# A change to a kernel

A Trainium2 kernel in raw Bass. Each change is traced through the code before it is run; then its result is given, and at the end why.

## The inputs

The reference program's inputs, by name, type and shape:

~~~text
L0_attn_hidden_states: float32 [4, 2048, 256]
L0_attn_in_proj_w: float32 [1024, 256]
L0_attn_conv_w: float32 [512, 4]
L0_attn_conv_b: float32 [512]
L0_attn_x_proj_w: float32 [96, 512]
L0_attn_dt_proj_w: float32 [512, 64]
L0_attn_dt_proj_b: float32 [512]
L0_attn_A_log: float32 [512, 16]
L0_attn_D_param: float32 [512]
L0_attn_out_proj_w: float32 [256, 512]
L0_ffn_w1_w: float32 [1024, 256]
L0_ffn_w1_s: float32 [1024]
L0_ffn_w2_w: float32 [1024, 256]
L0_ffn_w2_s: float32 [1024]
L0_ffn_h1_w: float32 [1024, 1024]
L0_ffn_h1_s: float32 [1024]
L0_ffn_h2_w: float32 [1024, 1024]
L0_ffn_h2_s: float32 [1024]
L0_ffn_w3_w: float32 [256, 1024]
L0_ffn_w3_s: float32 [256]
~~~

## The kernel

This version passes the check below. Parts that the changes do not touch are left out, as marked.

~~~python
import concourse.bass as bass
from concourse import mybir
from contextlib import ExitStack
import numpy as np
F32 = mybir.dt.float32
F32R = mybir.dt.float32r
BF16 = mybir.dt.bfloat16
I32 = mybir.dt.int32
ALU = mybir.AluOpType
ACT = mybir.ActivationFunctionType
P = 128
BATCH, SEQ, DM = 4, 2048, 256
DI, NS, DTR, TAPS = 512, 16, 64, 4
DH = 1024
NT = 512
TILES_B = SEQ // NT
TILES = BATCH * TILES_B
KM, KI, KH = DM // P, DI // P, DH // P
SUB = NT // P
# ... lines 20 to 29 stand in the diff
class Tile:
    def __init__(self, b, tt):
        self.b, self.tt = b, tt
    def count(self, per_tile, n):
        return self.b * (self.OF_STEP * per_tile) + (self.tt * per_tile + n)
    def following(self):
        if self.tt + 1 < self.OF_STEP:
            return type(self)(self.b, self.tt + 1)
        return type(self)(self.b + 1, 0)
class SeqTile(Tile):
    OF_STEP = TILES_B
    def number(self):
        return self.b * TILES_B + self.tt if isinstance(self.b, int) else None
class PairTile(Tile):
    OF_STEP = 2
def exists(t):
    return t.number() is None or 0 <= t.number() < TILES
def is_first(t):
    return t.number() == 0
BEFORE = SeqTile(0, -1)
OPENING = SeqTile(0, 0)
# ... lines 51 to 67 stand in the diff
    for back in range(1, NG):
        if DECAY_BANK[(g - back) % NG] == DECAY_BANK[g]:
            return g - back
def at_group(t, n):
    return (t, n) if n < NG else (t.following(), n - NG)
def dt_places(t, i, offset):
    for c in range(KI):
        if i == (DT_SLOTS[c] + offset) % NG:
# ... lines 76 to 82 stand in the diff
            return ctx.enter_context(nc.sbuf_tensor(name, shape, dt))
        def sem(name):
            return sems.enter_context(nc.semaphore(name))
        w_in = sb("w_in", [P, KM, 2 * DI])
# ... lines 87 to 97 stand in the diff
        dpar = sb("dpar", [P, KI])
        a_neg = sb("a_neg", [P, NG])
        zeros = sb("zeros", [P, KI * (TAPS - 1)])
        xT_sb = sb("xT_sb", [P, KM, NT])
        x_nat = sb("x_nat", [P, SUB, DM])
        res = sb("res", [P, SUB, DM])
# ... lines 104 to 125 stand in the diff
        consts = sem("consts")
# ... lines 127 to 142 stand in the diff
        folded = sem("folded")
        y_sb, gated = sem("y_sb"), sem("gated")
# ... lines 145 to 170 stand in the diff
                sp.dma_start(xT_sb[:], xT[t.b, :, t.tt * NT:(t.tt + 1) * NT]
                             .rearrange("(k p) t -> p k t", p=P)).then_inc(xT_in, 16)
# ... lines 173 to 183 stand in the diff
                sp.wait_ge(z_mm, t.count(KI, KI))
# ... lines 185 to 208 stand in the diff
            with sp.Fori(0, BATCH - 1) as b:
                for tt in range(TILES_B):
                    tile(SeqTile(b, tt))
            for t in LAST_ROW:
                tile(t)
            sp.wait_ge(x1_out, 16 * TILES + 16)
        @block.tensor
# ... lines 216 to 231 stand in the diff
            def z_product(t, j, k):
# ... lines 233 to 241 stand in the diff
            def conv_product(t, j, k):
                if k == 0:
                    if j == 0:
                        pe.wait_ge(x_sb, t.count(KI, KI))
# ... lines 246 to 252 stand in the diff
                    last.then_inc(conv_mm, 1)
# ... lines 254 to 332 stand in the diff
                        if exists(now):
                            step_sizes(now, c)
                    if exists(nxt.following()):
                        early(nxt.following(), i)
# ... lines 337 to 344 stand in the diff
                    tile(SeqTile(b, tt))
            for t in LAST_ROW:
                tile(t)
        @block.scalar
        def _(act):
# ... lines 350 to 354 left out
            act.sem_inc(decay, DECAY0)
            def front(t, i):
                par = t.tt % 2
# ... lines 358 to 365 stand in the diff
                if i == SILU_Z_SLOT:
                    act.wait_ge(z_sb, t.count(KI, KI))
                    act.activation(uz[par][:, KI:], uz[par][:, KI:], ACT.Silu).then_inc(silu_z, 1)
                    act.preload_act_table_set(EXP_LN)
                elif i == SILU_U_SLOT:
                    act.wait_ge(conv_sb, t.count(KI, KI))
                    act.activation(uz[par][:, 0:KI], uz[par][:, 0:KI], ACT.Silu).then_inc(silu_u, 1)
# ... lines 373 to 405 stand in the diff
                        if not is_first(t):
                            act.wait_ge(conv_mm, SeqTile(t.b, -1).count(KI, KI))
                        act.activation(xb[:, :, 0:TAPS - 1],
                                       zeros[:].rearrange("p (k w) -> p k w", k=KI),
                                       ACT.Copy).then_inc(halo, 1)
                    else:
                        act.wait_ge(conv_mm, SeqTile(t.b, t.tt - 1).count(KI, KI))
                        act.wait_ge(x_sb, SeqTile(t.b, t.tt - 1).count(KI, KI))
                        act.activation(xb[:, :, 0:TAPS - 1], xb[:, :, NT:NT + TAPS - 1],
                                       ACT.Copy).then_inc(halo, 1)
                for j in range(KI):
# ... lines 417 to 435 stand in the diff
                    act.activation(var4[:], mv[:, :, 1:2].rearrange("p a b -> p (a b)"), ACT.Ln,
                                   bias=eps_col[:]).then_inc(ln_act, 1)
                    act.wait_ge(ln_act, t.count(2, 1))
                    act.activation(y4[:], var4[:], ACT.Exp, scale=-0.5).then_inc(ln_act, 1)
                elif i == 11:
                    act.wait_ge(ln_pool, t.count(N_NEWTON, N_NEWTON))
                    for s in range(SUB):
                        act.activation(res[:, s, :], res[:, s, :], ACT.Identity, scale=y4[:, s:s + 1],
                                       bias=nb4[:, s:s + 1]).then_inc(ln_out, 1)
            for i in range(X_SLOTS[0], X_SLOTS[-1] + 2):
                early(OPENING, i)
# ... lines 447 to 460 stand in the diff
                        front(nxt, i)
                    for step in (1, 2, 3):
                        for now, c in dt_places(t, i, step):
# ... lines 464 to 474 left out
                norm(PAST, i)
        @block.gpsimd
# ... lines 477 to 496 stand in the diff
                    pool.tensor_tensor(sp_w[k][:], sp_r[k][:], uz[t.tt % 2][:, c, :], ALU.mult).then_inc(du, 1)
            def gate(t, c):
                pool.wait_ge(y_sb, t.count(KI, c + 1 + 1))
                pool.wait_ge(silu_z, t.count(1, 1))
                zs = uz[t.tt % 2]
                pool.tensor_tensor(zs[:, KI + c, :], zs[:, c, :], zs[:, KI + c, :], ALU.mult).then_inc(gated, 1)
            def norm(t):
                def done(n):
# ... lines 505 to 520 left out
                done(6)
                pool.tensor_scalar(nb4[:], nb4[:], -1.0, 0.0, ALU.mult, ALU.add).then_inc(ln_pool, 1)
# ... lines 523 to 541 stand in the diff
                    tile(SeqTile(b, tt))
            for t in LAST_ROW:
                tile(t)
            norm(PAST)
# ... lines 546 to 552 stand in the diff
            last.then_inc(consts, 1)
# ... lines 554 to 580 stand in the diff
                if step == 4:
                    dve.wait_ge(sp_act, t.count(4 * KI, 4 * c + 4))
                    dve.scalar_tensor_tensor(out=p_dt[:], in0=sp_w[k][:], scalar=-1.0, in1=p_dt[:],
# ... lines 584 to 594 stand in the diff
                dve.wait_ge(out_mm, t.count(SUB, s + 1))
                if s == 0:
# ... lines 597 to 599 left out
            def norm(t, i):
# ... lines 601 to 607 stand in the diff
                    dve.sem_inc(waited, 1)
                    for s in range(SUB):
                        dve.bn_aggr(mv[:, s, :], stats[:, s, :]).then_inc(ln_dve, 1)
# ... lines 611 to 632 stand in the diff
                            dve.wait_ge(x1_out, t.count(16, 16))
                        residual(t, SUM_SLOTS.index(i))
# ... lines 635 to 659 left out
def ffn_stage(nc, sems, ctx, split, branch, weights, x1, scales, s3, ident, out):
# ... lines 661 to 663 left out
    def sb(name, shape, dt=F32):
        return ctx.enter_context(nc.sbuf_tensor(tag + name, shape, dt))
    def sem(name):
        return sems.enter_context(nc.semaphore(tag + name))
# ... lines 668 to 672 left out
    res = sb("res", [P, SUB, DM])
# ... lines 674 to 679 left out
    bank = [ctx.enter_context(nc.psum_tensor(f"{tag}bank{i}", [P, NT], F32)) for i in range(8)]
# ... lines 681 to 685 left out
    silu, gate, gelu = sem("silu"), sem("gate"), sem("gelu")
# ... lines 687 to 689 left out
    waited = sem("waited")
# ... lines 691 to 693 left out
    def exists(t):
        return not isinstance(t.b, int) or t.b < STEPS
# ... lines 696 to 944 left out
def round_weights(nc, sems, ctx, a, flag):
# ... lines 946 to 950 left out
    with ExitStack() as own:
# ... lines 952 to 957 left out
        ones_set, rounded, took, counted, summed, checked = (
            sems.enter_context(nc.semaphore(s)) for s in
            ("ones_set", "w_rounded", "w_took", "w_counted", "w_summed", "w_checked"))
        with nc.Block() as block:
# ... lines 962 to 990 left out
            def _(pe):
                pe.wait_ge(ones_set, 1)
                for i in range(n):
                    pe.wait_ge(took, i + 1)
                    first_col = 0
                    while first_col < cols[i]:
                        width = min(NT, cols[i] - first_col)
                        last = pe.matmul(total[:, 0:width], ones[:], lost[i % 2][:, first_col:first_col + width],
# ... lines 999 to 1003 left out
def load_float32_weights(nc, sems, ctx, a, branch):
    weights = ctx.enter_context(nc.sbuf_tensor("weights_f32", [P, W_COLS], F32))
    loaded = sems.enter_context(nc.semaphore("weights_f32_in"))
    with nc.Block() as block:
        @block.sync
        def _(sp):
# ... lines 1010 to 1016 left out
            branch(sp, body)
    return weights
# ... lines 1019 to 1025 stand in the diff
        def when(value):
            def branch(eng, body):
# ... lines 1028 to 1031 left out
        with ExitStack() as ctx:
            weights = round_weights(nc, sems, ctx, a, flag)
            ffn_stage(nc, sems, ctx, True, when(1), weights, x1_rows, scales, a["s3"], a["ident"], out_rows)
        with ExitStack() as ctx:
# ... lines 1036 to 1067 stand in the diff
        "sh2": column(v["ffn_h2_s"]), "s3": np.broadcast_to(v["ffn_w3_s"], (P, DM)),
    }
# ... lines 1070 to 1073 left out
    x1 = nc.dram_tensor("x1", (BATCH, SEQ, DM), F32, kind="Internal").ap()
# ... lines 1075 to 1078 left out
~~~

## The check

Each version is built for the chip and then run in the instruction-level simulator with its race detector on. The run must end, and the outputs must be finite and agree with the reference within bounds. A version can fail by a data race, a semaphore race, a deadlock, NaN or inf, wrong values, a read of memory that it has not written, or a refusal by the build. The simulator fills memory that was never written with NaN and refuses most reads of bytes that still belong to an earlier tile.

## Change 1, to the kernel above

~~~diff
--- before.py
+++ after.py
@@ -20,10 +20,11 @@
 GD, GN = 32, 4
 QN = NS // GN
 JC = P // GD
-NK = KI * JC
-NG = NK * QN
-GC = JC * QN
-HSTEPS, DBSTEPS = 2, 2
+NK = KI * QN
+NG = NK * JC
+GC = QN * JC
+HSTEPS, DBSTEPS, HCSTEPS = 3, 2, 2
+QV = QN - 1
 EPS = 1e-5
 EXP_LN = "natural_log_exp_and_others"
 RSQRT_SEED = float(0x5F3759DF)
@@ -51,17 +52,22 @@
 SECOND = SeqTile(0, 1)
 LAST_ROW = [SeqTile(BATCH - 1, tt) for tt in range(TILES_B)]
 PAST = SeqTile(BATCH, 0)
-CONV_SLOTS = [i for i in range(KI * (TAPS + 1)) if i % (TAPS + 1) > 0]
-SILU_U_SLOT = 20
-XD_SLOTS = range(23, 23 + KI)
-ROWS = 2 * QN
-ROWS_SLOTS = range(28, 28 + ROWS)
-Z_SLOTS = range(36, 36 + KI * KM)
-X_SLOTS = range(49, 49 + KI * KM)
-DT_SLOTS = (28, 44, 60, 12)
-SILU_Z_SLOT = 56
-OUT_SLOTS = {57: ((0, 0, 2),), 58: ((1, 0, 2),), 59: ((0, 3, 3), (1, 3, 3)), 61: ((2, 0, 3),), 62: ((3, 0, 3),)}
-SUM_SLOTS = (59, 60, 62, 63)
+OFF = 24
+CONV_SLOTS = range(0, KI * TAPS)
+SILU_U_SLOT = 17
+XD_SLOTS = range(18, 18 + KI)
+DT_SLOTS = (26, 42, 58, 10)
+Z_SLOTS = range(29, 29 + KI * KM)
+ROWS_SLOTS = (38, 40, 42, 46, 50)
+ROWS = len(ROWS_SLOTS)
+X_SLOTS = (43, 44, 45, 45, 47, 48, 49, 49)
+ROWS_OF = (QN, QV, QN + 1, QN + 2, QN + 3)
+ROWS_BANK, X_BANK = (1, 0, 1, 0, 1), (0, 1, 1, 0)
+FOLD_AFTER = 10
+SKIP_AFTER, GATE_AFTER = GC - JC + FOLD_AFTER + 1, GC - JC + FOLD_AFTER + 3
+SILU_Z_SLOT = 53
+OUT_SLOTS = {50: ((0, 0, 2),), 51: ((1, 0, 2),), 52: ((0, 3, 3), (1, 3, 3)), 54: ((2, 0, 3),), 55: ((3, 0, 3),)}
+SUM_SLOTS = (53, 54, 56, 57)
 EXP_LEAD = 2
 DECAY_BANK = [g % 3 if g < NG - 1 else 1 for g in range(NG)]
 def decay_bank_before(g):
@@ -76,7 +82,7 @@
             wraps = DT_SLOTS[c] + offset >= NG
             yield (t if c == KI - 1 or wraps else t.following()), c
 def mamba_stage(nc, sems, xT, x, in_wT, conv_w, conv_b, xp_wT, dt_wT, dt_b, A_log, D_param, out_wT,
-                rep, fold, spread, ident, x1):
+                fold, spread, ident, x1):
     ctx = ExitStack()
     with ctx:
         def sb(name, shape, dt=F32):
@@ -87,11 +93,10 @@
         w_xp = sb("w_xp", [P, KI, DTR + 2 * NS])
         w_out = sb("w_out", [P, KI, DM])
         w_conv = sb("w_conv", [P, KI, TAPS, P])
-        rep_w = sb("rep_w", [P, P])
         fold_w = sb("fold_w", [P, GD])
-        w_rows = sb("w_rows", [DTR + 2 * NS, ROWS, P])
-        w_dt = w_rows[0:DTR, 0:KI, :].rearrange("p a m -> p (a m)")
-        spread_w = w_rows[DTR:DTR + 2 * NS]
+        w_dt = sb("w_dt", [DTR, DI])
+        w_spread = sb("w_spread", [P, 2 * QN, P], F32R)
+        spread_w = w_spread[DTR:P]
         taps = sb("taps", [P, KI, TAPS])
         cb = sb("cb", [P, KI])
         dtb = sb("dtb", [P, KI])
@@ -104,22 +109,24 @@
         xb = sb("xb", [P, KI, TAPS - 1 + NT])
         uz = [sb(f"uz{i}", [P, 2 * KI, NT]) for i in range(2)]
         d_bc = [sb(f"d_bc{i}", [P, JC, NT]) for i in range(2)]
-        b_rows = [sb(f"b_rows{i}", [P, QN, NT]) for i in range(2)]
-        c_rows = [sb(f"c_rows{i}", [P, QN, NT]) for i in range(2)]
-        sp_e = [sb(f"sp_e{i}", [P, NT]) for i in range(2)]
+        du_bc = [sb(f"du_bc{i}", [P, JC, NT]) for i in range(2)]
+        b_row = sb("b_row", [P, NT])
+        c_rows = sb("c_rows", [P, QN, NT])
+        sp_e = sb("sp_e", [P, NT])
         sp_w = [sb(f"sp_w{i}", [P, NT]) for i in range(2)]
         sp_r = [sb(f"sp_r{i}", [P, NT]) for i in range(2)]
-        db = sb("db", [P, DBSTEPS, QN, NT])
-        h = sb("h", [P, HSTEPS, QN, NT])
-        hc = sb("hc", [P, JC, QN, NT])
+        db = sb("db", [P, DBSTEPS, JC, NT])
+        h = sb("h", [P, HSTEPS, JC, NT])
+        hc = sb("hc", [P, HCSTEPS, JC, NT])
         state = sb("state", [P, NG])
         stats = sb("stats", [P, SUB, 6])
         mv = sb("mv", [P, SUB, 2])
         var4, y4, a4, nb4 = (sb(name, [P, SUB]) for name in ("var4", "y4", "a4", "nb4"))
         eps_col = sb("eps_col", [P, 1])
-        xd = sb("xd", [DTR + 2 * NS, NT])
+        xd = sb("xd", [DTR, NT])
+        bc = [sb(f"bc{i}", [P, NT], F32R) for i in range(2)]
         bank = [ctx.enter_context(nc.psum_tensor(f"bank{i}", [P, NT], F32)) for i in range(8)]
-        p_mm, p_dt, p_du, p_y, decays = bank[0:2], bank[2], bank[3], bank[4], bank[5:8]
+        p_mm, p_dt, p_b, p_y, decays = bank[0:2], bank[2], bank[3], bank[4], bank[5:8]
         weights_in = sem("weights_in")
         zeroed = sem("zeroed")
         a_exp = sem("a_exp")
@@ -127,16 +134,17 @@
         xT_in, x_in, x1_out = sem("xT_in"), sem("x_in"), sem("x1_out")
         x_mm, z_mm, conv_mm, xd_mm, rows_mm, dt_mm, out_mm = (
             sem(s) for s in ("x_mm", "z_mm", "conv_mm", "xd_mm", "rows_mm", "dt_mm", "out_mm"))
-        x_sb, z_sb, conv_sb, xd_sb, rows_sb, dt_sb, out_sb = (
-            sem(s) for s in ("x_sb", "z_sb", "conv_sb", "xd_sb", "rows_sb", "dt_sb", "out_sb"))
+        x_sb, z_sb, conv_sb, xd_sb, xd_lo, rows_sb, dt_sb, out_sb = (
+            sem(s) for s in ("x_sb", "z_sb", "conv_sb", "xd_sb", "xd_lo", "rows_sb", "dt_sb", "out_sb"))
         halo, silu_u, silu_z = sem("halo"), sem("silu_u"), sem("silu_z")
         sp_act = sem("sp_act")
         sp_dve = sem("sp_dve")
         delta, du = sem("delta"), sem("du")
         d_in = [sem("d_in0"), sem("d_in1")]
-        du_bc = sem("du_bc")
+        du_in = [sem("du_in0"), sem("du_in1")]
+        b_bc = sem("b_bc")
         decay = sem("decay")
-        dub = sem("dub")
+        db_dve, db_pool = sem("db_dve"), sem("db_pool")
         scanned = sem("scanned")
         saved = sem("saved")
         hc_done = sem("hc_done")
@@ -145,26 +153,25 @@
         ln_dve, ln_act, ln_pool, ln_out = sem("ln_dve"), sem("ln_act"), sem("ln_pool"), sem("ln_out")
         waited = sem("waited")
         N_NEWTON = 7
-        DECAY0, SCANNED0, SAVED0, HC0 = 32, 2 * QN, NK, HSTEPS
+        DECAY0, SCANNED0, SAVED0, HC0, FOLDED0, DVE0, POOL0, OUT0 = 2 * GC, 2 * JC, NK, QN, HCSTEPS, 2 * QV, 2, SUB + 1
         COPIES = 16 * JC * GN
         block = ctx.enter_context(nc.Block())
-        WEIGHTS = 13
+        WEIGHTS = 12
         @block.sync
         def _(sp):
             for dst, src in (
                 (w_in[:], in_wT.rearrange("(k p) e -> p k e", p=P)),
                 (w_xp[:], xp_wT.rearrange("(k p) e -> p k e", p=P)),
-                (w_dt, dt_wT),
+                (w_dt[:], dt_wT),
                 (w_out[:], out_wT.rearrange("(k p) e -> p k e", p=P)),
                 (taps[:], conv_w.rearrange("(k p) w -> p k w", p=P)),
                 (cb[:], conv_b),
                 (dtb[:], dt_b),
                 (dpar[:], D_param),
                 (a_neg[:], A_log),
-                (rep_w[:], rep),
                 (fold_w[:], fold),
-                (spread_w, spread),
-                (uz[1][:, 2, 0:P], ident),
+                (db[:, 0, 0:2, :].rearrange("p a t -> p (a t)")[DTR:P], spread),
+                (db[:, 1, 0, 0:P], ident),
             ):
                 sp.dma_start(dst, src).then_inc(weights_in, 16)
             def load_xT(t):
@@ -173,11 +180,24 @@
             def copy_d(t, c):
                 sp.wait_ge(delta, t.count(KI, c + 1))
                 sp.sem_inc(waited, 1)
-                sp.wait_ge(decay, t.count(NG, GC * (c - 2) + GC + DECAY0))
+                sp.wait_ge(decay, t.count(NG, GC * (c - 1) + DECAY0))
                 for j in range(JC):
                     for nn in range(GN):
                         sp.dma_start(d_bc[c % 2][nn * GD:(nn + 1) * GD, j, :],
                                      sp_r[c % 2][j * GD:(j + 1) * GD, :]).then_inc(d_in[c % 2], 16)
+            def copy_du(t, c):
+                sp.wait_ge(du, t.count(KI, c + 1))
+                sp.sem_inc(waited, 1)
+                sp.wait_ge(db_dve, t.count(KI * QV, QV * (c - 1) + DVE0))
+                sp.sem_inc(waited, 1)
+                sp.wait_ge(db_pool, t.count(KI, c - 1 + POOL0))
+                for j in range(JC):
+                    for nn in range(GN):
+                        sp.dma_start(du_bc[c % 2][nn * GD:(nn + 1) * GD, j, :],
+                                     sp_w[c % 2][j * GD:(j + 1) * GD, :]).then_inc(du_in[c % 2], 16)
+            def copies(t, c):
+                copy_d(t, c)
+                copy_du(t, c)
             def load_next(t):
                 sp.wait_ge(x_mm, t.count(KI, KI))
                 sp.sem_inc(waited, 1)
@@ -185,24 +205,24 @@
                 sp.sem_inc(waited, 1)
                 load_xT(t.following())
             load_xT(OPENING)
-            copy_d(OPENING, 0)
+            copies(OPENING, 0)
             load_next(OPENING)
-            for c in range(1, KI - 1):
-                copy_d(OPENING, c)
+            copies(OPENING, 1)
+            copies(OPENING, 2)
             def tile(t):
                 nxt = t.following()
                 rows = slice(t.tt * NT, (t.tt + 1) * NT)
-                sp.wait_ge(out_sb, t.count(SUB, 1))
+                sp.wait_ge(out_sb, t.count(SUB, OUT0))
                 sp.sem_inc(waited, 1)
                 sp.dma_start(x_nat[:], x[t.b, rows, :].rearrange("(s p) c -> p s c", p=P)).then_inc(x_in, 16)
-                copy_d(t, KI - 1)
+                copies(t, 3)
                 if exists(nxt):
-                    copy_d(nxt, 0)
+                    copies(nxt, 0)
                 if exists(nxt.following()):
                     load_next(nxt)
                 if exists(nxt):
-                    for c in range(1, KI - 1):
-                        copy_d(nxt, c)
+                    copies(nxt, 1)
+                    copies(nxt, 2)
                 sp.wait_ge(ln_out, t.count(SUB, 2 * SUB))
                 sp.sem_inc(waited, 1)
                 sp.dma_start(x1[t.b, rows, :].rearrange("(s p) c -> p s c", p=P), res[:]).then_inc(x1_out, 16)
@@ -216,16 +236,16 @@
         def _(pe):
             pe.wait_ge(weights_in, 16 * WEIGHTS)
             pe.wait_ge(consts, 2)
-            pe.sem_inc(folded, 1)
+            pe.sem_inc(folded, FOLDED0)
             def x_product(t, j, k):
                 if k == 0:
                     if j == 0:
                         pe.wait_ge(xT_in, t.count(16, 16))
-                    if j >= 2:
-                        pe.wait_ge(x_sb, t.count(KI, j - 1))
-                    elif not is_first(t):
-                        pe.wait_ge(z_sb, SeqTile(t.b, t.tt - 1).count(KI, j + 3))
-                last = pe.matmul(p_mm[j % 2][:], w_in[:, k, j * P:(j + 1) * P], xT_sb[:, k, :],
+                    if not is_first(t):
+                        pe.wait_ge(rows_sb, SeqTile(t.b, t.tt - 1).count(ROWS, (2, 3, 3, 4)[j]))
+                    if j == 2:
+                        pe.wait_ge(x_sb, t.count(KI, 2))
+                last = pe.matmul(p_mm[X_BANK[j]][:], w_in[:, k, j * P:(j + 1) * P], xT_sb[:, k, :],
                                  start=k == 0, stop=k == KM - 1)
                 if k == KM - 1:
                     last.then_inc(x_mm, 1)
@@ -233,9 +253,10 @@
                 if k == 0:
                     if j >= 2:
                         pe.wait_ge(z_sb, t.count(KI, j - 1))
-                    else:
-                        pe.wait_ge(rows_sb, t.count(ROWS, ROWS - 1 + j))
-                last = pe.matmul(p_mm[j % 2][:], w_in[:, k, DI + j * P:DI + (j + 1) * P], xT_sb[:, k, :],
+                    elif j == 1:
+                        pe.wait_ge(xd_sb, t.count(2, 2))
+                        pe.wait_ge(xd_lo, t.count(1, 1))
+                last = pe.matmul(p_mm[(1 + j) % 2][:], w_in[:, k, DI + j * P:DI + (j + 1) * P], xT_sb[:, k, :],
                                  start=k == 0, stop=k == KM - 1)
                 if k == KM - 1:
                     last.then_inc(z_mm, 1)
@@ -246,7 +267,7 @@
                     if j >= 2:
                         pe.wait_ge(conv_sb, t.count(KI, j - 1))
                     elif not is_first(t):
-                        pe.wait_ge(out_sb, SeqTile(t.b, t.tt - 1).count(SUB, 1))
+                        pe.wait_ge(out_sb, SeqTile(t.b, t.tt - 2).count(SUB, 3 + j + OUT0))
                 last = pe.matmul(p_mm[j % 2][:], w_conv[:, j, k, :], xb[:, j, k:k + NT],
                                  start=k == 0, stop=k == TAPS - 1)
                 if k == TAPS - 1:
@@ -254,79 +275,84 @@
             def front(t, i):
                 par = t.tt % 2
                 if i in CONV_SLOTS:
-                    conv_product(t, *divmod(CONV_SLOTS.index(i), TAPS))
-                elif i in Z_SLOTS:
-                    z_product(t, *divmod(Z_SLOTS.index(i), KM))
-                elif i in XD_SLOTS:
+                    conv_product(t, *divmod(i - CONV_SLOTS.start, TAPS))
+                if i in XD_SLOTS:
                     k = i - XD_SLOTS.start
                     if k == 0:
                         pe.wait_ge(conv_sb, t.count(KI, KI))
                         pe.wait_ge(silu_u, t.count(1, 1))
-                    last = pe.matmul(p_mm[1][0:DTR + 2 * NS, :], w_xp[:, k, :], uz[par][:, k, :],
+                    last = pe.matmul(p_mm[0][0:DTR + 2 * NS, :], w_xp[:, k, :], uz[par][:, k, :],
                                      start=k == 0, stop=k == KI - 1)
                     if k == KI - 1:
                         last.then_inc(xd_mm, 1)
-                elif i in ROWS_SLOTS:
-                    r = i - ROWS_SLOTS.start
-                    if r < 2:
-                        pe.wait_ge(xd_sb, t.count(1, 1))
-                    else:
-                        pe.wait_ge(rows_sb, t.count(ROWS, r - 1))
-                    pe.matmul(p_mm[r % 2][:], spread_w[:, r, :],
-                              xd[DTR:DTR + 2 * NS, :], start=True, stop=True).then_inc(rows_mm, 1)
+                if i in Z_SLOTS:
+                    z_product(t, *divmod(Z_SLOTS.index(i), KM))
+                if i in ROWS_SLOTS:
+                    rows(t, ROWS_SLOTS.index(i))
             def step_sizes(t, c):
-                pe.wait_ge(xd_sb, t.count(1, 1))
+                pe.wait_ge(xd_sb, t.count(2, 2))
                 if not (is_first(t) and c == 0):
                     pe.wait_ge(sp_dve, t.count(2 * KI, 2 * c))
-                pe.matmul(p_dt[:], w_dt[:, c * P:(c + 1) * P], xd[0:DTR, :],
-                          start=True, stop=True).then_inc(dt_mm, 1)
+                pe.matmul(p_dt[:], w_dt[:, c * P:(c + 1) * P], xd[:], start=True, stop=True).then_inc(dt_mm, 1)
+            def rows(t, r):
+                nxt = t.following()
+                if r < 2:
+                    pe.wait_ge(xd_lo, t.count(1, 1))
+                    pe.wait_ge(z_sb, t.count(KI, 3 + r))
+                else:
+                    pe.wait_ge(rows_sb, t.count(ROWS, 2 if r == 2 else r))
+                    if r > 2 and exists(nxt):
+                        pe.wait_ge(x_sb, nxt.count(KI, 1 if r == 3 else 3))
+                spread_rows(p_mm[ROWS_BANK[r]], t, ROWS_OF[r], rows_mm)
+            def spread_rows(dst, t, which, done):
+                pe.matmul(dst[:], spread_w[:, which, :], bc[t.tt % 2][DTR:P, :], start=True, stop=True).then_inc(done, 1)
             def early(t, i):
-                if i in X_SLOTS:
-                    x_product(t, *divmod(X_SLOTS.index(i), KM))
-            def spread_du(t, k):
-                c, j = divmod(k, JC)
-                if j == 0:
-                    pe.wait_ge(du, t.count(KI, c + 1))
-                pe.wait_ge(dub, t.count(NK, k + 1))
-                rows = slice(j * GD, (j + 1) * GD)
-                pe.matmul(p_du[:], rep_w[rows, :], sp_w[c % 2][rows, :], start=True, stop=True).then_inc(du_bc, 1)
-            def fold_chunk(t, c):
-                pe.wait_ge(y_sb, t.count(KI, c + 1))
-                pe.wait_ge(hc_done, t.count(NK, JC * (c + 1) + HC0))
-                for q in range(QN):
-                    for j in range(JC):
-                        last = pe.matmul(p_y[GD * j:GD * j + GD, :], fold_w[:], hc[:, j, q, :],
-                                         start=q == 0, stop=q == QN - 1, tile_position=(0, GD * j))
+                for use, slot in enumerate(X_SLOTS):
+                    if i == slot:
+                        x_product(t, *divmod(use, KM))
+            def spread_b(t, k):
+                c, q = divmod(k, QN)
+                if k == 0:
+                    pe.wait_ge(xd_lo, t.count(1, 1))
+                pe.wait_ge(db_dve, t.count(KI * QV, QV * c + q + DVE0))
+                spread_rows(p_b, t, q, b_bc)
+            def fold_step(t, k):
+                c, q = divmod(k, QN)
+                if q == 0:
+                    pe.wait_ge(y_sb, t.count(KI, c + 1))
+                pe.wait_ge(hc_done, t.count(NK, k + 1 + HC0))
+                for j in range(JC):
+                    last = pe.matmul(p_y[GD * j:GD * j + GD, :], fold_w[:], hc[:, k % HCSTEPS, j, :],
+                                     start=q == 0, stop=q == QN - 1, tile_position=(0, GD * j))
                 last.then_inc(folded, 1)
             def project(t, s, k_first, k_last):
                 pe.wait_ge(gated, t.count(KI, k_last + 1))
                 if k_first == 0:
-                    if s < 2:
-                        nxt = t.following()
-                        if exists(nxt.following()):
-                            pe.wait_ge(x_sb, nxt.following().count(KI, 3 + s))
-                        elif exists(nxt):
-                            pe.wait_ge(z_sb, nxt.count(KI, 3 + s))
-                        else:
-                            pe.wait_ge(out_sb, t.count(SUB, 1))
+                    nxt = t.following()
+                    if s >= 2:
+                        pe.wait_ge(out_sb, t.count(SUB, s - 1 + OUT0))
+                    elif not exists(nxt):
+                        pe.wait_ge(out_sb, t.count(SUB, OUT0))
+                    elif s == 0 and exists(nxt.following()):
+                        pe.wait_ge(x_sb, nxt.following().count(KI, KI))
                     else:
-                        pe.wait_ge(out_sb, t.count(SUB, s))
+                        pe.wait_ge(rows_sb, nxt.count(ROWS, ROWS - 1 + s))
                 zs = uz[t.tt % 2]
                 for k in range(k_first, k_last + 1):
                     last = pe.matmul(p_mm[s % 2][:, 0:DM], zs[:, KI + k, s * P:(s + 1) * P],
                                      w_out[:, k, :], start=k == 0, stop=k == KI - 1)
                 if k_last == KI - 1:
                     last.then_inc(out_mm, 1)
-            for i in X_SLOTS:
+            for i in range(X_SLOTS[0], X_SLOTS[-1] + 1):
                 early(OPENING, i)
             def tile(t):
                 nxt = t.following()
                 for i in range(NG):
-                    n = GC + i
-                    if n % QN == 1:
-                        now, g = at_group(t, n - 1 + 2 * QN)
-                        if exists(now):
-                            spread_du(now, g // QN)
+                    n = OFF + i
+                    if n % JC == 1:
+                        now, g = at_group(t, n - 1 + 2 * JC)
+                        if exists(now) and g // JC % QN < QV:
+                            spread_b(now, g // JC)
                     if exists(nxt):
                         front(nxt, i)
                     for now, c in dt_places(t, i, 0):
@@ -337,8 +363,10 @@
                     for part in OUT_SLOTS.get(i, ()):
                         if exists(t):
                             project(t, *part)
-                    if i % GC == 3 and exists(t):
-                        fold_chunk(t, i // GC)
+                    if n % JC == FOLD_AFTER % JC:
+                        now, g = at_group(t, n - FOLD_AFTER)
+                        if exists(now):
+                            fold_step(now, g // JC)
             tile(BEFORE)
             with pe.Fori(0, BATCH - 1) as b:
                 for tt in range(TILES_B):
@@ -358,8 +386,8 @@
                 for j in range(KI):
                     if i == Z_SLOTS[KM * j + KM - 1] + 1:
                         act.wait_ge(z_mm, t.count(KI, j + 1))
-                        act.activation(uz[par][:, KI + j, :], p_mm[j % 2][:], ACT.Copy).then_inc(z_sb, 1)
-                    if i == CONV_SLOTS[TAPS * j + TAPS - 1] + 1:
+                        act.activation(uz[par][:, KI + j, :], p_mm[(1 + j) % 2][:], ACT.Copy).then_inc(z_sb, 1)
+                    if i == CONV_SLOTS.start + TAPS * j + TAPS:
                         act.wait_ge(conv_mm, t.count(KI, j + 1))
                         act.activation(uz[par][:, j, :], p_mm[j % 2][:], ACT.Identity,
                                        bias=cb[:, j:j + 1]).then_inc(conv_sb, 1)
@@ -373,33 +401,42 @@
                     act.preload_act_table_set(EXP_LN)
                 elif i == XD_SLOTS.stop:
                     act.wait_ge(xd_mm, t.count(1, 1))
-                    act.activation(xd[:], p_mm[1][0:DTR + 2 * NS, :], ACT.Copy).then_inc(xd_sb, 1)
+                    act.activation(xd[:], p_mm[0][0:DTR, :], ACT.Copy).then_inc(xd_sb, 1)
+                    act.activation(bc[par][DTR:DTR + 2 * NS, :], p_mm[0][DTR:DTR + 2 * NS, :],
+                                   ACT.Copy).then_inc(xd_sb, 1)
                 elif i - 1 in ROWS_SLOTS:
-                    r = i - 1 - ROWS_SLOTS.start
+                    r = ROWS_SLOTS.index(i - 1)
                     act.wait_ge(rows_mm, t.count(ROWS, r + 1))
-                    act.activation((b_rows, c_rows)[r // QN][par][:, r % QN, :], p_mm[r % 2][:],
-                                   ACT.Copy).then_inc(rows_sb, 1)
+                    if r == 1:
+                        act.wait_ge(db_pool, t.count(KI, POOL0))
+                        dst = b_row[:]
+                    else:
+                        q = ROWS_OF[r] - QN
+                        act.wait_ge(hc_done, t.count(NK, q - QN + 1 + HC0))
+                        dst = c_rows[:, q, :]
+                    act.activation(dst, p_mm[ROWS_BANK[r]][:], ACT.Copy).then_inc(rows_sb, 1)
             def softplus(t, c, step):
                 k, x_ps = c % 2, p_dt
                 n = t.count(4 * KI, 4 * c)
                 if step == 1:
                     act.wait_ge(dt_mm, t.count(KI, c + 1))
-                    if not is_first(t) or c > 1:
-                        act.wait_ge(delta, t.count(KI, c - 1))
-                    act.activation(sp_e[k][:], x_ps[:], ACT.Abs, bias=dtb[:, c:c + 1]).then_inc(sp_act, 1)
+                    if not (is_first(t) and c == 0):
+                        act.wait_ge(delta, t.count(KI, c))
+                    act.activation(sp_e[:], x_ps[:], ACT.Abs, bias=dtb[:, c:c + 1]).then_inc(sp_act, 1)
                     act.wait_ge(sp_act, n + 1)
-                    act.activation(sp_e[k][:], sp_e[k][:], ACT.Exp, scale=-1.0).then_inc(sp_act, 1)
+                    act.activation(sp_e[:], sp_e[:], ACT.Exp, scale=-1.0).then_inc(sp_act, 1)
                 elif step == 2:
                     if not is_first(t) or c > 1:
-                        act.wait_ge(du_bc, t.count(NK, JC * (c - 1)))
                         act.wait_ge(d_in[k], t.count(2 * COPIES, COPIES * (c // 2)))
                         act.wait_ge(du, t.count(KI, c - 1))
                     act.activation(sp_r[k][:], x_ps[:], ACT.Relu, bias=dtb[:, c:c + 1]).then_inc(dt_sb, 1)
+                    if not is_first(t) or c > 1:
+                        act.wait_ge(du_in[k], t.count(2 * COPIES, COPIES * (c // 2)))
                     act.wait_ge(sp_act, n + 2)
-                    act.activation(sp_w[k][:], sp_e[k][:], ACT.Identity, bias=1.0).then_inc(sp_act, 1)
+                    act.activation(sp_w[k][:], sp_e[:], ACT.Identity, bias=1.0).then_inc(sp_act, 1)
                 elif step == 3:
                     act.wait_ge(dt_sb, t.count(KI, c + 1))
-                    act.activation(x_ps[:], sp_e[k][:], ACT.Ln, bias=1.0).then_inc(sp_act, 1)
+                    act.activation(x_ps[:], sp_e[:], ACT.Ln, bias=1.0).then_inc(sp_act, 1)
             def early(t, i):
                 if i == X_SLOTS[0]:
                     if t.tt == 0:
@@ -417,19 +454,19 @@
                     if i == X_SLOTS[KM * j + KM - 1] + 1:
                         act.wait_ge(halo, t.count(1, 1))
                         act.wait_ge(x_mm, t.count(KI, j + 1))
-                        act.activation(xb[:, j, TAPS - 1:], p_mm[j % 2][:], ACT.Copy).then_inc(x_sb, 1)
+                        act.activation(xb[:, j, TAPS - 1:], p_mm[X_BANK[j]][:], ACT.Copy).then_inc(x_sb, 1)
             def decay_of(t, g):
-                c, q, j = g // GC, g % QN, g // QN % JC
+                c, j = g // GC, g % JC
                 if g % GC == 0:
                     act.wait_ge(d_in[c % 2], t.count(2 * COPIES, COPIES * (c // 2 + 1)))
                 act.wait_ge(scanned, t.count(NG, decay_bank_before(g) + 1 + SCANNED0))
                 act.activation(decays[DECAY_BANK[g]][:], d_bc[c % 2][:, j, :], ACT.Exp,
                                scale=a_neg[:, g:g + 1]).then_inc(decay, 1)
             def save(t, k):
-                act.wait_ge(scanned, t.count(NG, QN * (k + 1) + SCANNED0))
-                src = (zeros[:, 0:QN] if t.tt == TILES_B - 1 else
+                act.wait_ge(scanned, t.count(NG, JC * (k + 1) + SCANNED0))
+                src = (zeros[:, 0:JC] if t.tt == TILES_B - 1 else
                        h[:, k % HSTEPS, :, NT - 1:NT].rearrange("p a b -> p (a b)"))
-                act.activation(state[:, QN * k:QN * (k + 1)], src, ACT.Copy).then_inc(saved, 1)
+                act.activation(state[:, JC * k:JC * (k + 1)], src, ACT.Copy).then_inc(saved, 1)
             def norm(t, i):
                 if i == 7:
                     act.wait_ge(ln_dve, t.count(2 * SUB, 2 * SUB))
@@ -447,14 +484,14 @@
             def tile(t):
                 nxt = t.following()
                 for i in range(NG):
-                    n = GC + i
+                    n = OFF + i
                     now, g = at_group(t, n + EXP_LEAD)
                     if exists(now):
                         decay_of(now, g)
-                    if n % QN == 1:
-                        now, g = at_group(t, n - 1 - QN)
+                    if n % JC == 1:
+                        now, g = at_group(t, n - 1 - JC)
                         if exists(now):
-                            save(now, g // QN)
+                            save(now, g // JC)
                     if exists(t):
                         norm(t, i)
                     if exists(nxt):
@@ -477,20 +514,29 @@
         def _(pool):
             pool.memset(zeros[:], 0.0).then_inc(zeroed, 1)
             pool.sem_inc(hc_done, HC0)
+            pool.sem_inc(db_pool, POOL0)
             def times_c(t, k):
-                c, j = divmod(k, JC)
-                pool.wait_ge(scanned, t.count(NG, QN * (k + 1) + SCANNED0))
-                if k == 0:
-                    pool.wait_ge(rows_sb, t.count(ROWS, ROWS))
-                if j == 0:
-                    pool.wait_ge(folded, t.count(KI, c + 1))
-                pool.tensor_tensor(hc[:, j], h[:, k % HSTEPS], c_rows[t.tt % 2][:], ALU.mult).then_inc(hc_done, 1)
+                q = k % QN
+                pool.wait_ge(scanned, t.count(NG, JC * (k + 1) + SCANNED0))
+                if k < QN:
+                    pool.wait_ge(rows_sb, t.count(ROWS, q + 2 if q else 1))
+                pool.wait_ge(folded, t.count(NK, k - HCSTEPS + 1 + FOLDED0))
+                pool.tensor_tensor(hc[:, k % HCSTEPS], h[:, k % HSTEPS],
+                                   c_rows[:, q, :].unsqueeze(1).broadcast_to([P, JC, NT]), ALU.mult).then_inc(hc_done, 1)
+            def times_b(t, k):
+                c = k // QN
+                pool.wait_ge(du_in[c % 2], t.count(2 * COPIES, COPIES * (c // 2 + 1)))
+                if c == 0:
+                    pool.wait_ge(rows_sb, t.count(ROWS, 2))
+                pool.wait_ge(scanned, t.count(NG, JC * (k - DBSTEPS + 1) + SCANNED0))
+                pool.tensor_tensor(db[:, k % DBSTEPS], du_bc[c % 2][:],
+                                   b_row[:].unsqueeze(1).broadcast_to([P, JC, NT]), ALU.mult).then_inc(db_pool, 1)
             def softplus(t, c, step):
                 k = c % 2
                 if step == 6:
                     pool.wait_ge(sp_dve, t.count(2 * KI, 2 * c + 2))
                     pool.wait_ge(dt_sb, t.count(KI, c + 1))
-                    pool.tensor_tensor(sp_r[k][:], sp_r[k][:], sp_e[k][:], ALU.subtract).then_inc(delta, 1)
+                    pool.tensor_tensor(sp_r[k][:], sp_r[k][:], sp_e[:], ALU.subtract).then_inc(delta, 1)
                 elif step == 7:
                     pool.wait_ge(delta, t.count(KI, c + 1))
                     pool.wait_ge(silu_u, t.count(1, 1))
@@ -523,19 +569,24 @@
             def tile(t):
                 nxt = t.following()
                 for i in range(NG):
-                    n = GC + i
-                    if n % QN == 0:
-                        now, g = at_group(t, n - QN)
+                    n = OFF + i
+                    if n % JC == 0:
+                        now, g = at_group(t, n + JC)
+                        if exists(now) and g // JC % QN == QV:
+                            times_b(now, g // JC)
+                        now, g = at_group(t, n - JC)
                         if exists(now):
-                            times_c(now, g // QN)
+                            times_c(now, g // JC)
                     for step in (6, 7):
                         for now, c in dt_places(t, i, step):
                             if exists(now):
                                 softplus(now, c, step)
                     if i == 8 and exists(t):
                         norm(t)
-                    if i % GC == 7 and exists(t):
-                        gate(t, i // GC)
+                    if n % GC == GATE_AFTER % GC:
+                        now, g = at_group(t, n - GATE_AFTER)
+                        if exists(now):
+                            gate(now, g // GC)
             tile(BEFORE)
             with pool.Fori(0, BATCH - 1) as b:
                 for tt in range(TILES_B):
@@ -546,7 +597,8 @@
         @block.vector
         def _(dve):
             dve.wait_ge(weights_in, 16 * WEIGHTS)
-            ident_sb = uz[1][:, 2, 0:P]
+            ident_sb = db[:, 1, 0, 0:P]
+            dve.tensor_copy(spread_w, db[:, 0, 0:2, :].rearrange("p a (g m) -> p (a g) m", m=P)[DTR:P])
             for j in range(KI):
                 for k in range(TAPS):
                     last = dve.tensor_scalar(w_conv[:, j, k, :], ident_sb, taps[:, j, k:k + 1], None, ALU.mult)
@@ -554,27 +606,32 @@
             dve.memset(eps_col[:], EPS)
             dve.wait_ge(a_exp, 1)
             dve.tensor_scalar(a_neg[:], a_neg[:], -1.0, None, ALU.mult).then_inc(consts, 1)
-            dve.memset(res[:], 0.0).then_inc(out_sb, 1)
+            dve.memset(res[:], 0.0).then_inc(out_sb, OUT0)
             dve.memset(state[:], 0.0).then_inc(saved, SAVED0)
             dve.sem_inc(scanned, SCANNED0)
-            dve.sem_inc(dub, 1)
+            dve.sem_inc(db_dve, DVE0)
             dve.sem_inc(y_sb, 1)
             dve.sem_inc(x1_out, 16)
             def times_b(t, k):
-                dve.wait_ge(du_bc, t.count(NK, k + 1))
-                if k == 0:
-                    dve.wait_ge(rows_sb, t.count(ROWS, QN))
-                dve.wait_ge(scanned, t.count(NG, QN * (k - DBSTEPS + 1) + SCANNED0))
-                dve.tensor_tensor(db[:, k % DBSTEPS], p_du[:].unsqueeze(1).broadcast_to([P, QN, NT]),
-                                  b_rows[t.tt % 2][:], ALU.mult).then_inc(dub, 1)
+                c, q = divmod(k, QN)
+                dve.wait_ge(b_bc, t.count(KI * QV, QV * c + q + 1))
+                if q == 0:
+                    dve.wait_ge(du_in[c % 2], t.count(2 * COPIES, COPIES * (c // 2 + 1)))
+                dve.wait_ge(scanned, t.count(NG, JC * (k - DBSTEPS + 1) + SCANNED0))
+                dve.tensor_tensor(db[:, k % DBSTEPS], p_b[:].unsqueeze(1).broadcast_to([P, JC, NT]),
+                                  du_bc[c % 2][:], ALU.mult).then_inc(db_dve, 1)
             def scan(t, g):
-                k, q = divmod(g, QN)
+                k, j = divmod(g, JC)
+                c, q = divmod(k, QN)
                 dve.wait_ge(decay, t.count(NG, g + 1 + DECAY0))
-                if q == 0:
-                    dve.wait_ge(dub, t.count(NK, k + 1 + 1))
-                    dve.wait_ge(saved, t.count(NK, k - 1 + SAVED0))
+                if j == 0:
+                    if q < QV:
+                        dve.wait_ge(db_dve, t.count(KI * QV, QV * c + q + 1 + DVE0))
+                    else:
+                        dve.wait_ge(db_pool, t.count(KI, c + 1 + POOL0))
+                    dve.wait_ge(saved, t.count(NK, k - HSTEPS + 1 + SAVED0))
                     dve.wait_ge(hc_done, t.count(NK, k - HSTEPS + 1 + HC0))
-                dve.tensor_tensor_scan(h[:, k % HSTEPS, q, :], decays[DECAY_BANK[g]][:], db[:, k % DBSTEPS, q, :],
+                dve.tensor_tensor_scan(h[:, k % HSTEPS, j, :], decays[DECAY_BANK[g]][:], db[:, k % DBSTEPS, j, :],
                                        state[:, g:g + 1], ALU.mult, ALU.add).then_inc(scanned, 1)
             def softplus(t, c, step):
                 k = c % 2
@@ -584,11 +641,16 @@
                                              op0=ALU.add, op1=ALU.subtract).then_inc(sp_dve, 1)
                 elif step == 5:
                     dve.wait_ge(sp_dve, t.count(2 * KI, 2 * c + 1))
-                    dve.scalar_tensor_tensor(out=sp_e[k][:], in0=p_dt[:], scalar=0.0, in1=sp_e[k][:],
+                    dve.scalar_tensor_tensor(out=sp_e[:], in0=p_dt[:], scalar=0.0, in1=sp_e[:],
                                              op0=ALU.max, op1=ALU.subtract).then_inc(sp_dve, 1)
+            def low_rows(t):
+                rows = bc[t.tt % 2]
+                dve.wait_ge(xd_sb, t.count(2, 2))
+                dve.tensor_tensor(rows[DTR + 2 * NS:P, :], p_mm[0][DTR:DTR + 2 * NS, :],
+                                  rows[DTR:DTR + 2 * NS, :].bitcast(F32), ALU.subtract).then_inc(xd_lo, 1)
             def skip(t, c):
                 u = uz[t.tt % 2][:, c, :]
-                dve.wait_ge(folded, t.count(KI, c + 1 + 1))
+                dve.wait_ge(folded, t.count(NK, QN * (c + 1) + FOLDED0))
                 dve.scalar_tensor_tensor(out=u, in0=u, scalar=dpar[:, c:c + 1], in1=p_y[:],
                                          op0=ALU.mult, op1=ALU.add).then_inc(y_sb, 1)
             def residual(t, s):
@@ -601,7 +663,7 @@
                 if STATS_SLOT <= i < STATS_SLOT + SUB:
                     s = i - STATS_SLOT
                     if s == 0:
-                        dve.wait_ge(out_sb, t.count(SUB, 1))
+                        dve.wait_ge(out_sb, t.count(SUB, OUT0))
                     dve.bn_stats(stats[:, s, :], res[:, s, :]).then_inc(ln_dve, 1)
                 elif i == AGGR_SLOT:
                     dve.wait_ge(ln_dve, t.count(2 * SUB, SUB))
@@ -611,22 +673,26 @@
             def tile(t):
                 nxt = t.following()
                 for i in range(NG):
-                    n = GC + i
+                    n = OFF + i
                     if exists(t):
                         norm(t, i)
                     now, g = at_group(t, n)
                     if exists(now):
                         scan(now, g)
-                    if n % QN == 0:
-                        now, g = at_group(t, n + QN)
-                        if exists(now):
-                            times_b(now, g // QN)
+                    if n % JC == 0:
+                        now, g = at_group(t, n + JC)
+                        if exists(now) and g // JC % QN < QV:
+                            times_b(now, g // JC)
                     for step in (4, 5):
                         for now, c in dt_places(t, i, step):
                             if exists(now):
                                 softplus(now, c, step)
-                    if i % GC == 6 and exists(t):
-                        skip(t, i // GC)
+                    if i == XD_SLOTS.stop + 1 and exists(nxt):
+                        low_rows(nxt)
+                    if n % GC == SKIP_AFTER % GC:
+                        now, g = at_group(t, n - SKIP_AFTER)
+                        if exists(now):
+                            skip(now, g // GC)
                     if i in SUM_SLOTS and exists(t):
                         if i == SUM_SLOTS[0]:
                             dve.wait_ge(ln_out, t.count(SUB, SUB))
@@ -1019,7 +1085,7 @@
 def program(nc, a, x1, out):
     with ExitStack() as sems:
         mamba_stage(nc, sems, a["xT"], a["x"], a["in_wT"], a["conv_w"], a["conv_b"], a["xp_wT"], a["dt_wT"],
-                    a["dt_b"], a["A_log"], a["D_param"], a["out_wT"], a["rep"], a["fold"], a["spread"], a["ident"], x1)
+                    a["dt_b"], a["A_log"], a["D_param"], a["out_wT"], a["fold"], a["spread"], a["ident"], x1)
         x1_rows, out_rows = (v.rearrange("b l c -> (b l) c") for v in (x1, out))
         scales = [a["s1"], a["s2"], a["sh1"], a["sh2"]]
         flag = sems.enter_context(nc.sbuf_tensor("flag", [P, 1], I32))
@@ -1036,32 +1102,29 @@
             weights = load_float32_weights(nc, sems, ctx, a, when(0))
             ffn_stage(nc, sems, ctx, False, when(0), weights, x1_rows, scales, a["s3"], a["ident"], out_rows)
 def shape_constants():
-    rep = np.zeros((P, P), np.float32)
     fold = np.zeros((P, GD), np.float32)
-    spread = np.zeros((2 * NS, ROWS, P), np.float32)
+    spread = np.zeros((2, 2 * NS, 2 * QN, P), np.float32)
     for p in range(P):
         nn, dd = divmod(p, GD)
         fold[p, dd] = 1
-        for j in range(JC):
-            rep[j * GD + dd, p] = 1
-        for r in range(ROWS):
-            spread[GN * r + nn, r, p] = 1
-    return rep, fold, spread, np.eye(P, dtype=np.float32)
+        for r in range(2 * QN):
+            spread[:, GN * r + nn, r, p] = 1
+    return fold, spread.reshape(4 * NS, -1), np.eye(P, dtype=np.float32)
 def kernel(**inputs):
     import concourse.bacc as bacc
     from concourse.bass_utils import run_bass_kernel_spmd
     v = {k.removeprefix("L0_"): np.asarray(x) for k, x in inputs.items()}
-    rep, fold, spread, ident = shape_constants()
+    fold, spread, ident = shape_constants()
     def column(x):
         return np.ascontiguousarray(x.reshape(-1, P).T)
-    a_log = v["attn_A_log"].reshape(KI, JC, GD, QN, GN).transpose(4, 2, 0, 1, 3).reshape(P, NG)
+    a_log = v["attn_A_log"].reshape(KI, JC, GD, QN, GN).transpose(4, 2, 0, 3, 1).reshape(P, NG)
     arrays = {
         "x": v["attn_hidden_states"],
         "xT": v["attn_hidden_states"].transpose(0, 2, 1),
         "in_wT": v["attn_in_proj_w"].T, "conv_w": v["attn_conv_w"], "conv_b": column(v["attn_conv_b"]),
         "xp_wT": v["attn_x_proj_w"].T, "dt_wT": v["attn_dt_proj_w"].T, "dt_b": column(v["attn_dt_proj_b"]),
         "A_log": a_log, "D_param": column(v["attn_D_param"]), "out_wT": v["attn_out_proj_w"].T,
-        "rep": rep, "fold": fold, "spread": spread, "ident": ident,
+        "fold": fold, "spread": spread, "ident": ident,
         "w1T": v["ffn_w1_w"].T, "w2T": v["ffn_w2_w"].T, "h1T": v["ffn_h1_w"].T, "h2T": v["ffn_h2_w"].T,
         "w3T": v["ffn_w3_w"].T,
         "s1": column(v["ffn_w1_s"]), "s2": column(v["ffn_w2_s"]), "sh1": column(v["ffn_h1_s"]),
~~~

### Trace

1. Hunks, in order.
- Constants: a step k is now (c, q) and a group g is (k, j). NK=16, NG=64, GC=16, `HSTEPS`=3, `QV`=3, `OFF`=24, new slot tables, `ROWS`=5, `X_BANK`, `ROWS_BANK`.
- SBUF: `rep_w` removed. New `w_spread` and `bc[2]` (F32R), `du_bc[2]`; single `b_row`, `c_rows`, `sp_e`; `hc` has 2 steps; bank 3 becomes `p_b`.
- Semaphores: new `xd_lo`, `du_in[2]`, `b_bc`, `db_dve`, `db_pool`. DECAY0=32, SCANNED0=8, SAVED0=16, HC0=4, FOLDED0=2, DVE0=6, POOL0=2, OUT0=5.
- SP: 12 weight loads, `spread` and `ident` staged in `db`, `copy_du`.
- PE: new waits and banks for x, z, conv, xd; `rows`, `spread_b`, `fold_step`, `project`.
- ACT: `bc` copy, rows copies, softplus on one `sp_e`.
- Pool: `times_c`, new `times_b`. DVE: `spread_w` copy, `times_b`, `scan`, `low_rows`, `skip`.
- Host: `spread` doubled, `a_log` reordered.

2. Space. Added per partition: `du_bc` 16 KiB, `h` +8, `bc` 4, `w_dt` 2, `b_row` 2: 32 KiB. Removed: `b_rows` 16, `c_rows` 8, `hc` 16, `sp_e` 2, `rep_w` 0.5. The total shrinks.

3. Setup and operands. The tuple has 12 entries, equal to `WEIGHTS`. `spread` is (64, 1024), matching `db[:, 0, 0:2]` on partitions 64..127. DVE reads the staged `db[:,0]` and `db[:,1]`, then overwrites `db` in `times_b`; that waits `b_bc`, which follows PE's `wait_ge(consts, 2)`. Pool's first `db` write waits `du_in`, downstream of PE too. `spread_rows` has both operands F32R starting at partition 64, K=64. `bc[64:96]` is written by ACT, `bc[96:128]` by `low_rows`; readers wait `xd_lo`, which follows `xd_sb` 2. `low_rows` has one PSUM and one SBUF input. Pool operands are all SBUF. Whether the build accepts F32R outputs from ACT and DVE, or an output at partition 96 with inputs at 64, the Trainium skill does not say.

4. Bank `p_mm[0]` over one slot cycle.
- conv j=0 waits `out_sb` of tt-2, count 3+OUT0: with four real increments per tile plus 5, that is residual s=2 (bank 0). j=1 gives s=3 (bank 1). For tile 1 the values are -4+8=4 and 5, met by the initial 5.
- conv j=2 waits `conv_sb` 1. xd waits `conv_sb` KI.
- ACT reads at slot 22, quadrants 0..2; `low_rows` reads quadrant 2 only after `xd_sb` 2, so no collision.
- z j=1 waits `xd_sb` 2 and `xd_lo`; z j=3 waits `z_sb` 2.
- rows r=1 waits `z_sb` 4; x j=0 waits `rows_sb` 2; r=3 waits `x_sb` 1; x j=3 waits `rows_sb` 4; `project` s=0 waits `x_sb` KI of the tile after next.
Each writer waits for the previous reader.

5. Bank `p_mm[1]`. z j=0 has no wait, but follows PE's `conv_sb` KI wait at slot 18. z j=2 waits `z_sb` 1; r=0 `z_sb` 3; r=2 `rows_sb` 2 (covers r=0); x j=1 `rows_sb` 3; x j=2 `x_sb` 2; r=4 `x_sb` 3; `project` s=1 `rows_sb` 5; s=3 `out_sb` 2+OUT0 = residual 1. For the opening tile x j=3 on bank 0 is covered by the `x_sb` 2 wait at j=2. In the last tiles r=3 without `nxt` waits `rows_sb` 3, covering r=1, and `project` s=0 waits `rows_sb` 4.

6. Single `c_rows` and `b_row`. r=0 (q=0, ACT slot 39) waits `hc_done` 16T+1; with HC0=4 that is step 12 of the previous tile, the last reader of q=0. Pool runs it at n=56, slot 32. q=1,2,3 need steps 13,14,15 at slots 36,40,44; ACT is at 43,47,51. Readers wait `rows_sb` 1,3,4,5 at slots 48,52,56,60. `b_row` waits `db_pool` 4T+2, the previous tile's k=15 at slot 32; its reader at slot 48 waits `rows_sb` 2. No cycle forms.

7. `du_bc` and `copy_du`. Overwrite for chunk c must follow readers of c-2. `db_dve` target 12T+3(c-1)+6 means 3(c-1) real products, all of chunk c-2; `db_pool` c-1 real, likewise. For c=0, T=0: 3 ≤ 6 and 1 ≤ 2. `COPIES`=256 for 16 DMAs, waited in full. `sp_w[k]` is rewritten only after `du_in[k]`. A second batch on `du_in[k]` is issued after `du`, after ACT's wait on the first batch, and after DVE and Pool consumed it, so a partial count cannot satisfy a wait.

8. Timing against deadlock. dt c=0 of the next tile at slot 26, `du` at 33, DVE `times_b` k=0 at n=60, slot 36. c=1 at 42/49 feeds k=4 at slot 52; c=2 at 58/1 feeds slot 4; c=3 at 10/17 feeds slot 20. SP's `copies(t,3)` needs chunk 1 products (slot 60 earlier, Pool slot 0) and decay of group 31 (slot 5). SP's first wait `out_sb` OUT0 is residual 3 at slot 57 of the previous cycle; `copies(t,2)` precedes it, and `ln_out` at slot 11 precedes `copies(t,3)` at 17. All producers are earlier in slot order.

9. `p_b`, `db`, `h`, `hc`. `spread_b` waits 3c+q real `db_dve`, the previous reader; PE slot n=4k-7, DVE reads at 4k-4. `db[k%2]` waits `scanned` through step k-2 on both engines. Is `h[k%3]` consistent across tiles with NK=16? Step 15 uses slot 0 and step 0 of the next tile also uses slot 0, since k restarts. The scan of next-tile k=0 waits `saved` at t.count(16, 0-3+1+16): real saves 16T-2, that is through step 13 of the previous tile. `hc_done` at 16T-2+4: real 16T-2, through step 13 also. Neither covers step 15's readers of `h[:,0]`.

10. Following that. Step 15 scans at n=60..63 (slots 36..39). Next tile's k=0, j=0 scans at slot 40, writing `h[:,0,0]`. Pool's `times_c(t,15)` runs at n=64, slot 40, after `scanned` through step 15, reading `h[:,0]`; ACT's `save(t,15)` reads it at slot 41. This also corrects step 6: `times_c` k runs at n=4k+4, so steps 12..15 sit at slots 28..40, still before ACT's waits. Does another wait of that scan cover it? `decay` for g=0 is issued by ACT at slot 38, before `save`. `db_dve` is DVE's own. Nothing reaches Pool's step 15 or ACT's save. Pool's read can start as soon as step 15's scans finish, exactly when DVE starts overwriting. The race first occurs at the boundary of tile 0 and tile 1.

11. Remaining places. `hc[k%2]` and `db[k%2]` divide 16 evenly; `folded` and `skip` counts (4(c+1)+2) agree. `save` for k=0 (slot 45) follows normally. The `a_log` transpose gives (c,q,j), matching g. `sp_e` rewrite waits `delta` c.

12. Weighing. The write of `h[:,0]` at each tile start is unordered with Pool's and ACT's reads of step 15 on every schedule, because 16 is not a multiple of 3. A build refusal over F32R would come earlier but is not shown by any printed line. The forecast is a data race.

Verdict before the run: it fails with a data race (chance of passing: 4 in 100).

### Result

The version failed with a data race.

~~~text
RaceCondition: Single-core race (core 0)
READ(h) without proper synchronization with prior op WRITE(h) which is DVE instruction #122, but this READ is only synchronized with DVE instructions through #121.
Prior Instruction I-8671 : DVE TensorScalarPtr wait:S[hc_done]>=R[DVE_tmp_8668] out=[dt.float32@h_set:[[6144, 128], [1, 512]]] in=[dt.float32@bank5_set:[[512, 128], [1, 512]], dt.float32@state_set:[[64, 128], [1, 1]], dt.float32@db_set:[[4096, 128], [1, 512]]] op0=AluOpType.mult reverse0=False op1=AluOpType.add reverse1=False apply_transpose=False is_tensor_scalar_addr=False is_scalar_tensor_tensor=True is_tensor_tensor_scan=True negate_second_output=False  update:S[scanned]++1
Current Instruction I-6939 :  PL TensorTensor wait:S[folded]>=R[Pool_tmp_6936] out=[dt.float32@hc_set+2048:[[4096, 128], [1, 2048]]] in=[dt.float32@h_set:[[6144, 128], [1, 2048]], dt.float32@c_rows_set+1536:[[2048, 128], [0, 4], [1, 512]]] op=AluOpType.mult  update:S[hc_done]++1
~~~

## Trying a fix

Steps 9 and 10 already found it. DVE's write is the scan with `state` at 0 and `h` at 0: group 0 of the next tile. Pool's read has `h` at 0, `hc` at 2048 and `c_rows` at 1536: `times_c` for step 15. `HSTEPS` 3 does not divide `NK` 16; a depth of 4 makes the modular waits true.

~~~diff
--- before.py
+++ after.py
@@ -24,5 +24,5 @@
 NG = NK * JC
 GC = QN * JC
-HSTEPS, DBSTEPS, HCSTEPS = 3, 2, 2
+HSTEPS, DBSTEPS, HCSTEPS = 4, 2, 2
 QV = QN - 1
 EPS = 1e-5
~~~

With depth 4, step 0 waits for the previous tile's step 12, the last user of slot 0, on both `saved` and `hc_done`; step 15 uses slot 3. The initial counts 16 and 4 still suffice. `h` grows by 8 KiB per partition, inside the 10.5 KiB that the change freed. `db` and `hc` have depth 2, which divides 16, and `DECAY_BANK` treats its last group apart. The main risk is a fault in later tiles that this race hid. Chance of passing: 84 in 100.

The patched version passed the check.

The run confirms that with `HSTEPS` = 4 the check finds no fault, so no later race was hidden; it was not run on a chip. The patch cures the fault: each slot of `h` has the same holder order across tiles. It gives up the three-slot `h` and 8 KiB of the 10.5 KiB freed per partition, but no overlap. `db`, `hc` and `DECAY_BANK` need no mending.

## Why change 1 failed

The rule is from the Trainium skill, "Trainium Architecture — The Big Picture": engines synchronize only through semaphores, so a slot that other engines read may be overwritten only after a wait that reaches its last readers. On a chip Pool could multiply overwritten values (not run). Before the change these lines were protected because `HSTEPS` = 2 divides 16.

The trace in hindsight. Steps 9 and 10 decided it.

Step 6, "at slots 48,52,56,60", is false: `times_c` k runs at n=4k+4, so the next tile's steps 0..3 read at 44, 48, 52, 56. Step 10 corrected only steps 12..15.

Step 12, "at each tile start is unordered with Pool's and ACT's reads", is too wide: when `t.tt == TILES_B - 1`, `save` reads `zeros`, so only Pool's read races there.

The result settles the doubt of steps 3 and 12: the build accepted the F32R outputs and the output at partition 96. Steps 4, 5 and 8 rested on the `out_sb` increment of `residual`, which is in left-out lines; the patched version passed with those waits as they stand.

To carry over. When a change alters the depth of a rotating buffer indexed `k % depth` and k restarts each tile, check whether the depth divides the step count. If it does not, work out at the tile boundary which step last held the slot and whether the writer's waits reach that step's readers.
